# A change to a kernel

A Trainium2 kernel in Tile. Each change is traced through the code before it is run; then its result is given, and at the end why.

## The inputs

From the reference program:

~~~python
kernel_name = 'mk_gnn_resnorm_d4_gnn_r16_9bc49c'
~~~

The reference program's inputs, by name, type and shape:

~~~text
x: float32 [3125, 128]
src: int32 [50000]
dst: int32 [50000]
edge_attr_128: float32 [50000, 128]
edge_weight: float32 [50000]
L0_gnn_W1: float32 [128, 128]
L0_gnn_b1: float32 [128]
L0_gnn_W2: float32 [128, 128]
L0_gnn_b2: float32 [128]
L0_gnn_W3: float32 [128, 128]
L0_gnn_b3: float32 [128]
L1_gnn_weight_l: float32 [128, 128]
L1_gnn_weight_r: float32 [128, 128]
L1_gnn_att: float32 [1, 4, 32]
L1_gnn_bias: float32 [128]
L2_gnn_W_f: float32 [384, 128]
L2_gnn_b_f: float32 [128]
L2_gnn_W_s: float32 [384, 128]
L2_gnn_b_s: float32 [128]
L3_gnn_conv_W: float32 [10, 128, 128]
L3_gnn_conv_b: float32 [10, 128]
L3_gnn_ln_g: float32 [10, 128]
L3_gnn_ln_b: float32 [10, 128]
L3_gnn_res_W: float32 [128, 128]
L3_gnn_res_b: float32 [128]
L3_gnn_res_g: float32 [128]
L3_gnn_res_beta: float32 [128]
~~~

## The kernel

This version passes the check below. Parts that the changes do not touch are left out, as marked.

~~~python
import math
from contextlib import ExitStack
import concourse.bass as bass
import concourse.tile as tile
from concourse import mybir
from concourse._compat import with_exitstack
from concourse.masks import make_identity
F32 = mybir.dt.float32
I32 = mybir.dt.int32
BF16 = mybir.dt.bfloat16
AF = mybir.ActivationFunctionType
OP = mybir.AluOpType
# ... lines 13 to 15 left out
P = 128
D = 128
# ... lines 18 to 22 left out
CK = 5
# ... lines 24 to 30 left out
WIN = 5
SIDE = 4
WHOLE = (6, 12, 18, 24)
WHOLE_TILES = CK * len(WHOLE)
# ... lines 35 to 44 left out
def tile_gnn_stack(ctx: ExitStack, tc: tile.TileContext, a: dict, out: bass.AP):
# ... lines 46 to 48 left out
    NT = NP // P
# ... lines 50 to 96 left out
        nc.vector.scalar_tensor_tensor(at, src, float(BW), dst, op0=OP.mult, op1=OP.add)
# ... lines 98 to 106 left out
    def load_nodes(queue=nc.sync):
        queue.dma_start(x, a["x"].rearrange("(t p) d -> p t d", p=P))
# ... lines 109 to 128 left out
        at = (g % ROWS) * G
        return [held[name][:, at:at + G] for name in names]
    def follow(ins, before):
        tc.add_manual_dep(ins.ins, before.ins.name, ORDER, reason="their order")
    class InOrder:
        def __init__(self, engine):
            self.engine, self.last = engine, None
        def __getattr__(self, name):
            def issue(*args, **kwargs):
                ins = getattr(self.engine, name)(*args, **kwargs)
                if self.last:
                    follow(ins, self.last)
                self.last = ins
                return ins
            return issue
# ... lines 144 to 170 left out
    NS = NCH // SC
# ... lines 172 to 277 left out
                before = b3.tile([P, KC], F32, name="before")
# ... lines 279 to 298 left out
                    at = b3.tile([P, KC], I32, name="at")
# ... lines 300 to 321 left out
    class SortedEdges:
# ... lines 323 to 343 left out
            at = scratch.tile([P, KT, 2], I32, name="at")
# ... lines 345 to 358 left out
        def prepare(self, scratch, ps, ve):
            def tile(name, dtype=F32):
                return scratch.tile([P, KT, 2, P], dtype, name=name)
# ... lines 362 to 365 left out
            for k in range(KT):
# ... lines 367 to 381 left out
                nc.scalar.activation(self.place[:, c], twice(0), AF.Copy)
                nc.scalar.activation(self.low[:, c], twice(1), AF.Copy)
# ... lines 384 to 387 left out
                rest = scratch.tile([P, P], F32, name="rest", bufs=2)
                for i in range(3):
                    ve.tensor_copy(self.parts[:, i, c], of[:, :, None].to_broadcast([P, P, 2]))
                    if i < 2:
                        ve.tensor_sub(rest, of, self.parts[:, i, c, 0])
                        of = rest
# ... lines 394 to 423 left out
        def build(self, strips, pool, ps, adj, use, ready):
# ... lines 425 to 427 left out
            strip, steps, turns, M = {}, [], 0.0, NT * WIN
            for g, (c0, n) in enumerate(chunks):
                place, heavy = hot.pop(g)
                for s0 in range(c0, c0 + n, SIDE):
# ... lines 432 to 441 left out
                    lanes.scalar.activation(
                        strip[b][:, :, d0:d0 + m * WIN].rearrange("p t (c d) -> p t c d", d=WIN),
                        side[:, :m * M].rearrange("p (c t d) -> p t c d", t=NT, d=WIN), AF.Copy)
# ... lines 445 to 452 left out
                    if last:
                        k = strip[b][:, :, :min(N - b * BW, BW)]
                        nc.sync.dma_start(adj.bank(b)[:, :, :k.shape[2]], k)
                        steps.append(use(b, k))
                        turns = min(turns, 0.0) - 2.5
                    turns += 1.25
                    while turns >= 1.0 and steps:
                        turns -= 1.0
                        if next(steps[0], self) is self:
                            steps.pop(0)
                    if not steps:
# ... lines 464 to 466 left out
            for left in steps:
# ... lines 468 to 494 left out
    def transposed_x(pool, ps, xT=None):
# ... lines 496 to 505 left out
    class Lanes:
        def free(self):
            self.tensor, self.vector, self.scalar = nc.tensor, nc.vector, nc.scalar
        def pin(self):
            self.tensor, self.vector, self.scalar = map(InOrder, (nc.tensor, nc.vector, nc.scalar))
    lanes = Lanes()
    lanes.free()
    class Convolutions:
        def __init__(self, one, ps, adj, xs, po=3, aggT=None):
# ... lines 515 to 518 left out
        def pieces(self, stream, hold, resident, queue=None):
            self.stream, self.hold, self.queue = stream, hold, queue or nc.sync
            self.keeps = [(b, j) for j in reversed(range(NT // CK)) for b in range(NBK)][:resident]
            self.kept = {} if queue else {k: self.load(hold, *k) for k in self.keeps}
        def load(self, pool, b, j):
            k = pool.tile([P, CK, BW], F32, name=f"adj{b}_{j}" if pool is self.hold else "adj_k")
            w = min(BW, N - b * BW)
            after_writers(self.queue.dma_start(k[:, :, :w], self.adj.bank(b)[:, j * CK:(j + 1) * CK, :w]),
# ... lines 527 to 543 left out
        def sums(self, xs, b, w, done, strip=None, begin=0):
# ... lines 545 to 562 left out
            else:
                lanes.scalar.activation(self.aggT[:, c0:c1], acc[:, :c1 - c0], AF.Copy)
# ... lines 565 to 597 left out
    def l0_layers(one, rows, ps, conv, next_layer=None):
# ... lines 599 to 630 left out
    def l0_sorted(edges, adj, attention):
# ... lines 632 to 635 left out
        ):
# ... lines 637 to 653 left out
            ):
                load_nodes(nc.scalar)
                conv.xs[0] = hold.tile([P, NT, D], F32, name="xs0")
                conv.pieces(stream, hold, 6, InOrder(nc.sync))
# ... lines 658 to 662 left out
    def l1():
# ... lines 664 to 667 left out
        ):
# ... lines 669 to 690 left out
            with (
                tc.tile_pool(name="l1_ps_e", bufs=1, space=PSUM) as ps_e,
                tc.tile_pool(name="l1_ps_s", bufs=2, space=PSUM) as ps_s,
            ):
                held = {}
                for g in range(NG):
# ... lines 697 to 703 left out
                    same = two.tile([P, KC, G], F32, name="same")
                    other = two.tile([P, KC, G], F32, name="other")
                    for j in range(KC):
                        nc.vector.tensor_scalar(same[:, j, :], drow, cols.dst_f[:, c0 + j:c0 + j + 1], None,
                                                op0=OP.is_equal)
                        nc.scalar.activation(other[:, j, :], same[:, j, :], AF.Copy, bias=-BIG, scale=BIG)
# ... lines 710 to 773 left out
    def l2():
# ... lines 775 to 778 left out
        ):
# ... lines 780 to 793 left out
            with tc.tile_pool(name="l2_ps0", bufs=2, space=PSUM) as ps:
                xT = transposed_x(one, ps)
                for t in range(NT):
# ... lines 797 to 800 left out
                    nc.scalar.activation(h[:, 1], pp[:, 1], AF.Copy)
                    for r, tab in enumerate((to_dst, to_src)):
                        nc.sync.dma_start(tab[t * P:(t + 1) * P, :].rearrange("p (s d) -> p s d", d=D), h[:, r])
            with (
                tc.tile_pool(name="l2_ps_z", bufs=2, space=PSUM) as ps_z,
                tc.tile_pool(name="l2_ps_s", bufs=2, space=PSUM) as ps_s,
# ... lines 807 to 818 left out
                    zj = ahead.tile([P, KC, 2 * D], F32, name="zj")
# ... lines 820 to 822 left out
                    same = two.tile([P, KC, G], F32, name="same")
# ... lines 824 to 853 left out
    def moments(pool, t, ve, ac, eps):
# ... lines 855 to 859 left out
        ac.activation(rs[:, 1:2], mv[:, 1:2], AF.Ln, bias=eps)
        ac.activation(rs[:, 0:1], rs[:, 1:2], AF.Exp, scale=-0.5)
# ... lines 862 to 870 left out
    def three_parts(to, of):
        for i in range(3):
            last = nc.scalar.activation(to[:, i], of, AF.Copy)
# ... lines 874 to 876 left out
    def first_of(s):
        return nc.values_load(first_i[0:1, s:s + 1], engines=(mybir.EngineType.SP,), min_val=0,
# ... lines 879 to 883 left out
    class Attention:
# ... lines 885 to 946 left out
            nc.sync.dma_start(self.bias, bass.AP(tensor=v.tensor, offset=v.offset, ap=[[0, P], [1, D]]))
        def tables(self, pool, ps, t0, t1):
            n = t1 - t0
            def to(table):
                return table[t0 * P:t1 * P]
            nc.scalar.dma_start(to(self.before).rearrange("(t p) d -> p t d", p=P), x[:, t0:t1, :])
            pt = ps.tile([P, 512], F32, name="side", bufs=3).rearrange("p (t c) -> p t c", c=P)
            for t in range(n):
                nc.tensor.transpose(pt[:, t, :], x[:, t0 + t, :], ident)
            xT = pool.tile([P, 4, P], F32, name="xT", bufs=1)
            nc.scalar.activation(xT[:, :n], pt[:, :n], AF.Copy)
            r = pool.tile([P, 4, D], F32, name="r", bufs=2)
            parts = pool.tile([P, 4, 3, D], BF16, name="parts", bufs=2)
            for u in range(0, n, 2):
                m = min(2, n - u)
                pp = ps.tile([P, 512], F32, name="side", bufs=3).rearrange("p (t c) -> p t c", c=2 * D)
                for i in range(m):
                    nc.tensor.matmul(pp[:, i, :], xT[:, u + i, :], self.wlr, start=True, stop=True)
                nc.scalar.activation(r[:, u:u + m], pp[:, :m, D:], AF.Copy)
                rest, of = pool.tile([P, 2, D], F32, name="rest", bufs=2), pp[:, :m, :D]
                for i in range(3):
                    self.evict = nc.scalar.activation(parts[:, u:u + m, i], of, AF.Copy)
                    if i < 2:
                        nc.vector.tensor_sub(rest[:, :m], of, parts[:, u:u + m, i])
                        of = rest[:, :m]
            nc.scalar.dma_start(to(self.right).rearrange("(t p) d -> p t d", p=P), r[:, :n])
            nc.scalar.dma_start(to(self.left).rearrange("(t p) a d -> p t a d", p=P), parts[:, :n])
    class Gated:
        def __init__(self):
            self.to_dst = dram.tile([NP + P, 3, 2 * D], BF16, name="s2_to_dst")
            self.to_src = dram.tile([NP, 2 * D], F32, name="s2_to_src")
            self.local = dram.tile([NCH * P], BF16, name="s2_local")
            self.after = dram.tile([NP + P, D], F32, name="s2_after")
        def load(self, pool, ve, sp):
            def tile(name, shape, dtype=F32):
                t = pool.tile(shape, dtype, name=name)
                setattr(self, name, t)
                return t
            tile("b", [P, 2, 2, D])
            ve.memset(self.b, 0.0)
            ve.memset(tile("ones", [P, P]), 1.0)
            ve.memset(tile("eps", [P, 1]), EPS)
            zero = self.b.rearrange("p r s d -> p (r s d)")[:, :3 * D]
            sp.dma_start(self.to_dst[NP:].rearrange("p a b -> p (a b)"), zero.bitcast(BF16))
            sp.dma_start(self.after[NP - P:NP], zero[:, :D])
            sp.dma_start(self.before[NP:], zero[:, :D])
            tile("w", [D, 2, 2, D])
            tile("w_edge", [D, 2, D])
            for s, n in enumerate("fs"):
                sp.dma_start(self.w[:, :, s, :], a["L2_gnn_W_" + n][:2 * D].rearrange("(r k) d -> k r d", k=D))
                sp.dma_start(self.w_edge[:, s, :], a["L2_gnn_W_" + n][2 * D:])
                v = a["L2_gnn_b_" + n]
                sp.dma_start(self.b[0:1, :, s, :], bass.AP(tensor=v.tensor, offset=v.offset,
                                                           ap=[[0, 1], [0, 2], [1, D]]))
            sp.dma_start(tile("src_i", [P, NCH], I32), a["src_c"])
            sp.dma_start(tile("dst_i", [P, NCH], I32), a["dst_c"])
            sp.dma_start(tile("origin_i", [1, NCH], I32), a["dst_c"][0:1, :])
            tile("dl", [P, NCH])
            tile("third", [P, 1])
            tile("threes", [P, FEW])
            nc.gpsimd.iota(self.threes, pattern=[[3, FEW]], base=3, channel_multiplier=0,
                           allow_small_or_imprecise_dtypes=True)
        def prepare(self, ve):
            ve.tensor_scalar_mul(self.w[:, :, 0, :], self.w[:, :, 0, :], -1.0)
            ve.tensor_scalar_mul(self.w_edge[:, 0, :], self.w_edge[:, 0, :], -1.0)
            ve.tensor_scalar_mul(self.b[:, :, 0, :], self.b[:, :, 0, :], -1.0)
            ve.tensor_tensor(self.dl.rearrange("p (s c) -> p s c", c=SC),
                             self.dst_i.rearrange("p (s c) -> p s c", c=SC),
                             first_f[:, :NS, None].to_broadcast([P, NS, SC]), op=OP.subtract)
            ve.tensor_scalar(self.origin_i, self.origin_i, float(N - 1), 3.0, op0=OP.min, op1=OP.mult)
            ve.scalar_tensor_tensor(self.threes, self.threes, 0.0, iota_p.to_broadcast([P, FEW]), op0=OP.add,
                                    op1=OP.is_le, accum_out=self.third)
        def load_places(self, pool, sp):
            self.by_stretch = pool.tile([NS, SE], I32, name="by_stretch")
            sp.dma_start(self.by_stretch, a["dst_r"].rearrange("(s e) -> s e", e=SE))
            self.origin = pool.tile([NS, len(BLOCKS)], F32, name="origin")
            self.lrow = pool.tile([NS, SE], BF16, name="lrow")
        def places(self, ve, queue):
            for b, (c0, n) in enumerate(BLOCKS):
                ve.tensor_scalar_min(self.origin[:, b:b + 1], self.by_stretch[:, c0 * P:c0 * P + 1], float(N - 1))
# ... lines 1027 to 1033 stand in the diff
            for q in range(m):
                pe.transpose(ps[:, q * P:(q + 1) * P], x[:, u + q, :], ident)
            xT = pool.tile([D, 2 * P], F32, name="xT", bufs=3)
            ac.activation(xT[:, :m * P], ps[:, :m * P], AF.Copy)
            yield
            ps = room()
            for q in range(m):
# ... lines 1041 to 1047 stand in the diff
            ps = room()
            pe.matmul(ps[:, :w], self.ones, self.b.rearrange("p r s d -> p (r s d)")[:, :w],
                      start=True, stop=False, skip_group_check=True)
            for q in range(m):
                pe.matmul(ps[:, q * 2 * D:(q + 1) * 2 * D], xT[:, q * P:(q + 1) * P],
# ... lines 1053 to 1059 stand in the diff
                if i < 2:
                    ve.tensor_sub(rest, of, parts[:, :, i])
                    of = rest
                    yield
            queue.dma_start(self.to_dst[u * P:(u + m) * P].rearrange("(t p) i d -> p t i d", p=P), parts)
    def l1_sorted(at, gated, keep):
        right, left, before, after, local, logits = at.right, at.left, at.before, at.after, at.local, at.logits
        fresh, src_o, dl, att, bias, apart, step = (at.fresh, at.src_o, at.dl, at.att, at.bias, at.apart, at.step)
        with (
            tc.tile_pool(name="s1", bufs=1) as one,
            tc.tile_pool(name="s1_rows", bufs=2) as two,
            tc.tile_pool(name="s1_ahead", bufs=3) as ahead,
        ):
            eps = one.tile([P, 1], F32, name="eps")
            nc.vector.memset(eps, EPS)
            gated.pool, gated.before = one, after
            with (
                tc.tile_pool(name="s1_ps_z", bufs=3, space=PSUM) as ps_z,
                tc.tile_pool(name="s1_ps_e", bufs=2, space=PSUM) as ps_e,
                tc.tile_pool(name="s1_ps_s", bufs=1, space=PSUM) as ps_s,
                tc.tile_pool(name="s1_ps_w", bufs=1, space=PSUM) as ps_w,
            ):
                tables = nc.scalar.preload_act_table_set("natural_log_exp_and_others")
                follow(tables, at.evict)
                pe_, ve, ac, sp = map(InOrder, (nc.tensor, nc.vector, nc.scalar, nc.sync))
                ac.last = tables
                iota_ps = ps_w.tile([P, P], F32, name="iota_ps")
                ve.tensor_copy(iota_ps, iota_f)
                st = [{} for _ in range(NS)]
                def load(s):
                    t = st[s]
                    t["first"] = first_of(s)
                    t["hl"] = two.tile([P, 3, D], BF16, name="hl")
                    sp.dma_start(t["hl"], left[bass.ds(t["first"], P)])
                    t["drow"] = two.tile([P, SE], BF16, name="drow")
                    sp.dma_start(t["drow"], bass.AP(tensor=local.tensor, offset=local.offset + s * SE,
                                                    ap=[[0, P], [1, SE]]))
                    t["xj"] = one.tile([P, SC, D], F32, name="xj", bufs=6)
                    for c in range(SC):
                        gather(t["xj"][:, c, :], right, src_o, s * SC + c)
                def select(s):
                    t = st[s]
                    t["of_node"] = two.tile([P, SE], BF16, name="of_node")
                    ve.tensor_scalar(t["of_node"], t["drow"], iota_p, None, op0=OP.is_equal)
                def inputs(s, b):
                    t, (c0, n) = st[s], BLOCKS[b]
                    t["zT", b] = zT = ps_z.tile([D, 4 * P], F32, name="zT")
                    for c in range(n):
                        pe_.matmul(zT[:, c * P:(c + 1) * P], t["xj"][:, c0 + c, :], ident, is_transpose=True,
                                   start=(c == 0), stop=False, skip_group_check=True)
                    for i in range(3):
                        pe_.matmul(zT[:, :n * P], t["hl"][:, i, :], t["of_node"][:, c0 * P:(c0 + n) * P],
                                   start=False, stop=(i == 2), skip_group_check=True)
                    t["leaky", b] = leaky = ahead.tile([D, 4 * P], F32, name="leaky")
                    ac.activation(leaky[:, :n * P], zT[:, :n * P], AF.Copy, scale=SLOPE)
                def positive(s, b):
                    t, n = st[s], BLOCKS[b][1]
                    leaky = t["leaky", b]
                    ve.tensor_max(leaky[:, :n * P], t.pop(("zT", b))[:, :n * P], leaky[:, :n * P])
                def logit(s, b):
                    t, (c0, n) = st[s], BLOCKS[b]
                    e = ps_e.tile([HEADS, 4 * P], F32, name="e")
                    pe_.matmul(e[:, :n * P], att, t.pop(("leaky", b))[:, :n * P], start=True, stop=True)
                    if b == 0:
                        t["e"] = two.tile([HEADS, P, SC], F32, name="logit")
                    ac.activation(t["e"][:, :, c0:c0 + n].rearrange("h p c -> h c p"),
                                  e[:, :n * P].rearrange("h (c p) -> h c p", p=P), AF.Copy)
                def keep_logits(s):
                    sp.dma_start(logits[:, NEAR + s * SE:NEAR + (s + 1) * SE],
                                 st[s]["e"].rearrange("h p c -> h (p c)"))
                def neighbours(s):
                    t = st[s]
                    t["xw"] = two.tile([P, D], F32, name="xw")
                    sp.dma_start(t["xw"], before[bass.ds(t["first"], P)])
                    t["near"] = two.tile([P, HEADS, SPAN], F32, name="near")
                    sp.dma_start(t["near"], bass.AP(
                        tensor=logits.tensor, offset=logits.offset + s * SE,
                        ap=[[SC, P], [2 * NEAR + NCH * P, HEADS], [1, SPAN]]))
                def place(s, b):
                    t, (c0, n) = st[s], BLOCKS[b]
# ... lines 1140 to 1144 left out
                def weights(s):
# ... lines 1146 to 1158 left out
                    ac.activation(w.rearrange("p c h -> p h c"), top, AF.Exp)
# ... lines 1160 to 1182 left out
                def rows(s):
# ... lines 1184 to 1195 left out
                    moments(two, t, ve, ac, eps)
                def finish(s):
                    sp.dma_start(after[bass.ds(st[s]["first"], P)], normalized(two, st[s], ve))
                    st[s] = {"agg": st[s]["agg"]}
                def fetch(j):
                    sp.dma_start(x[:, j * CK:(j + 1) * CK, :],
                                 after[j * CK * P:(j + 1) * CK * P].rearrange("(t p) d -> p t d", p=P))
                NK = len(BLOCKS)
                load(0)
                select(0)
                made = []
                pairs = {(NS - 9 + i, 0): i for i in range(7)}
                pairs.update({(NS - 1, 1): 7, (NS - 1, 3): 8, (NS, 1): 9})
                assert len(pairs) * 2 == WHOLE_TILES and NS - 9 > WHOLE[0] + 2 and NS - 1 > WHOLE[-1] + 2
                assert all(CK * sum(c + 2 < s for c in WHOLE) >= 2 * i + 2 for (s, b), i in pairs.items())
                def room():
                    return ps_z.tile([D, 4 * P], F32, name="zT")
                for s in range(NS + 4):
                    for b in range(NK):
                        if b == 0 and s + 1 < NS:
                            load(s + 1)
                        if s < NS:
                            inputs(s, b)
                        r, q = divmod(s * NK + b - 2, NK)
                        if 0 <= r < NS:
                            logit(r, q)
                        if b == 0 and 0 <= s - 3 < NS:
                            for q in range(NK):
                                messages(s - 3, q)
                            carry(s - 3)
                        if b == 1:
                            if 0 <= s - 1 < NS:
                                keep_logits(s - 1)
                            if 0 <= s - 3 < NS:
                                add_up(s - 3)
                            if s + 1 < NS:
                                select(s + 1)
                            if 0 <= s - 2 < NS:
                                for q in range(NK):
                                    place(s - 2, q)
                        if b == 2:
                            if 0 <= s - 2 < NS:
                                neighbours(s - 2)
                            if 0 <= s - 3 < NS:
                                rows(s - 3)
                        if b == 3:
                            if 0 <= s - 2 < NS:
                                weights(s - 2)
                            if 0 <= s - 3 < NS:
                                finish(s - 3)
                            if s - 2 in WHOLE:
                                fetch(WHOLE.index(s - 2))
                            if s == 1:
                                gated.load(keep, ve, sp)
                            if s == 3:
                                gated.prepare(ve)
                                gated.load_places(one, sp)
                            if s == 5:
                                gated.places(ve, sp)
                        if s < NS:
                            positive(s, b)
                        if (s, b) in pairs:
                            made.append(gated.steps(2 * pairs[s, b], room, pe_, ve, ac, ac))
                        made = [g for g in made if next(g, made) is not made]
                assert not made
            nc.sync.dma_start(x[:, WHOLE_TILES:, :], after[WHOLE_TILES * P:NP].rearrange("(t p) d -> p t d", p=P))
    def l2_sorted(conv, gated):
        with (
            tc.tile_pool(name="s2_adj", bufs=3) as stream,
            tc.tile_pool(name="s2", bufs=1) as one,
            tc.tile_pool(name="s2_rows", bufs=2) as two,
            tc.tile_pool(name="s2_zj", bufs=3) as zj,
        ):
            preparation = tc.tile_pool(name="s2_prep", bufs=1)
            prep = preparation.__enter__()
            to_dst, to_src, local = gated.to_dst, gated.to_src, gated.local
            before, after, src_i, dl, origin_i, third, w2, eps = (getattr(gated, n) for n in (
                "before", "after", "src_i", "dl", "origin_i", "third", "w_edge", "eps"))
            gated.pool = prep
            apart = one.tile([P, P], F32, name="apart")
# ... lines 1276 to 1283 stand in the diff
            preparation.__exit__(None, None, None)
            with (
                tc.tile_pool(name="s2_ahead", bufs=3) as ahead,
                tc.tile_pool(name="s2_ps_z", bufs=3, space=PSUM) as ps_z,
                tc.tile_pool(name="s2_ps_s", bufs=1, space=PSUM) as ps_s,
            ):
                tables = nc.scalar.preload_act_table_set("natural_log_exp_and_others")
                follow(tables, evict)
                pe_, ve, ac, sp = map(InOrder, (nc.tensor, nc.vector, nc.scalar, nc.sync))
                ac.last = tables
                iota_ps = ps_s.tile([P, P], F32, name="iota_ps")
                ve.tensor_copy(iota_ps, iota_f)
                st = [{} for _ in range(NS)]
                rows_of = to_dst.rearrange("n i d -> (n i) d")
                NK = len(BLOCKS)
                def load(s):
                    t = st[s]
                    t["first"] = first_of(s)
                    t["xw"] = two.tile([P, D], F32, name="xw")
                    sp.dma_start(t["xw"], before[bass.ds(t["first"], P)])
                    t["zj"] = zj.tile([P, SC, 2 * D], F32, name="zj")
                    for j in range(SC):
                        gather(t["zj"][:, j, :], to_src, src_i, s * SC + j)
                def load_block(s, b):
                    t, (j0, n) = st[s], BLOCKS[b]
                    e0 = s * SE + j0 * P
                    origin = nc.values_load(origin_i[0:1, s * SC + j0:s * SC + j0 + 1], engines=(mybir.EngineType.SP,),
                                            min_val=0, max_val=3 * (N - 1),
                                            skip_runtime_bounds_check_because="a destination")
                    t["td", b] = td = ahead.tile([3 * FEW, 2 * D], BF16, name="td", bufs=6)
                    sp.dma_start(td, rows_of[bass.ds(origin, 3 * FEW)])
                    t["eaT", b] = eaT = ahead.tile([D, 4 * P], F32, name="eaT", bufs=5)
                    sp.dma_start(eaT[:, :n * P], a["ea_t"][:, e0:e0 + n * P])
                def load_places(s):
                    st[s]["drow"] = drow = two.tile([3 * FEW, SE], BF16, name="drow", bufs=1)
                    sp.dma_start(drow, bass.AP(tensor=local.tensor, offset=local.offset + s * SE,
                                               ap=[[0, 3 * FEW], [1, SE]]))
                def select(s):
                    t = st[s]
                    t["of_node"] = of_node = two.tile([3 * FEW, SE], BF16, name="of_node")
                    ve.tensor_scalar(of_node, t.pop("drow"), third[:3 * FEW], None, op0=OP.is_equal)
                def products(s, b):
                    t, (j0, n) = st[s], BLOCKS[b]
                    eaT, td = t.pop(("eaT", b)), t.pop(("td", b))
                    t["pz", b] = pz = ps_z.tile([P, 4, 2 * D], F32, name="pz")
                    for j in range(n):
                        e = slice(j * P, (j + 1) * P)
                        pe_.matmul(pz[:, j, :], eaT[:, e], w2.rearrange("k s d -> k (s d)"),
                                   start=True, stop=False)
                        pe_.matmul(pz[:, j, :], t["of_node"][:, (j0 + j) * P:(j0 + j + 1) * P], td, start=False, stop=True)
                def soften(s, b):
                    t, (j0, n) = st[s], BLOCKS[b]
                    t["z", b] = z = ahead.tile([P, 4, 2 * D], F32, name="z")
                    ve.tensor_add(z[:, :n], t["pz", b][:, :n], t["zj"][:, j0:j0 + n])
                    t["soft", b] = soft = ahead.tile([P, 4, 2 * D], F32, name="soft")
                    ac.activation(soft[:, :n], z[:, :n], AF.Abs)
                def soften_more(s, b):
                    n = BLOCKS[b][1]
                    soft = st[s].pop(("soft", b))
                    ac.activation(soft[:, :n], soft[:, :n], AF.Exp, scale=-1.0)
                    ac.activation(st[s]["pz", b][:, :n], soft[:, :n], AF.Ln, bias=1.0)
                def gate_core(s, b):
                    t, n = st[s], BLOCKS[b][1]
                    z, soft = t.pop(("z", b)), t["pz", b]
                    t["gate", b] = gate = ahead.tile([P, 4, D], F32, name="gate")
                    ve.scalar_tensor_tensor(gate[:, :n], z[:, :n, :D], 0.0, soft[:, :n, :D], op0=OP.max, op1=OP.add)
                    ac.activation(gate[:, :n], gate[:, :n], AF.Exp, scale=-1.0)
                    ve.scalar_tensor_tensor(soft[:, :n, D:], z[:, :n, D:], 0.0, soft[:, :n, D:],
                                            op0=OP.max, op1=OP.add)
                def messages(s, b):
                    t, (j0, n) = st[s], BLOCKS[b]
                    if b == 0:
                        t["msg"] = two.tile([P, SC, D], F32, name="msg")
                    ve.tensor_mul(t["msg"][:, j0:j0 + n], t.pop(("gate", b))[:, :n],
                                  t.pop(("pz", b))[:, :n, D:])
                def place(s, b):
                    t, (j0, n) = st[s], BLOCKS[b]
                    if b == 0:
                        t["of_edge"] = two.tile([P, SC, P], F32, name="of_edge")
                    ve.tensor_tensor(
# ... lines 1364 to 1376 left out
                def rows(s):
                    t = st[s]
                    t["agg"] = agg = two.tile([P, D], F32, name="agg")
                    ac.activation(agg, t["sums"], AF.Copy)
                    t["u"] = u = two.tile([P, D], F32, name="u")
                    ve.scalar_tensor_tensor(u, t["xw"], 2.0, t["sums"], op0=OP.mult, op1=OP.add)
                    moments(two, t, ve, ac, eps)
# ... lines 1384 to 1391 left out
                def scale(j):
                    for q in range(j * CK, (j + 1) * CK):
                        ac.activation(conv.xs[0][:, q, :], x[:, q, :], AF.Copy, scale=dinv[:, q:q + 1])
# ... lines 1395 to 1406 left out
                def add_unit(n):
# ... lines 1408 to 1411 left out
                    else:
                        ac.activation(to, acc, AF.Copy)
                FIRST = WHOLE[0] + 1
                steps = [(s, b) for s in range(NS) for b in range(NK)]
                load_places(0)
                load(0)
                for k in range(4):
                    load_block(*steps[k])
# ... lines 1420 to 1422 left out
                for k in range(len(steps) + NK):
# ... lines 1424 to 1430 left out
                    if k + 4 < len(steps):
                        load_block(*steps[k + 4])
                    if b == 0 and s + 1 < NS:
                        load(s + 1)
                    if k + 1 < len(steps):
                        products(*steps[k + 1])
                    if b == 0 and s - 1 - FIRST in sums_of:
                        unit(s - 1 - FIRST, room, range(3, CK))
                    if b == 1 and s:
                        add_up(s - 1)
                    if k < len(steps):
                        soften(s, b)
                    if 0 <= k - 1 < len(steps):
                        gate_core(*steps[k - 1])
                    if k < len(steps):
# ... lines 1446 to 1452 left out
                    if 0 <= k - 1 < len(steps):
                        messages(*steps[k - 1])
# ... lines 1455 to 1460 left out
                    if b == 3 and FIRST <= s < NS:
                        room = ps_s.tile([P, 512], F32, name="sums")
                        unit(s - FIRST, room, range(3))
# ... lines 1464 to 1539 left out
    with (
        tc.tile_pool(name="front", bufs=1, side="right") as scratch,
        tc.tile_pool(name="front_ps", bufs=1, space=PSUM) as ps,
    ):
        ve = InOrder(nc.vector)
# ... lines 1545 to 1548 left out
    with tc.If(flag == 1) as sorted_edges:
        adj = Stored()
        with tc.tile_pool(name="early", bufs=1) as early:
            attention, gated = Attention(early), Gated()
            l0_sorted(edges, adj, attention)
            gated_pool = tc.tile_pool(name="gated", bufs=1, side="right")
            l1_sorted(attention, gated, gated_pool.__enter__())
        with tc.tile_pool(name="l3_first", bufs=1) as first:
            aggT = edges.data.rearrange("p i c two -> p (i c two)").bitcast(F32)
            conv = Convolutions(first, None, adj, [first.tile([P, NT, D], F32, name="xs0"), None], aggT=aggT)
            l2_sorted(conv, gated)
# ... lines 1560 to 1599 left out
~~~

## The check

Each version is built for the chip and then run in the instruction-level simulator with its race detector on. The run must end, and the outputs must be finite and agree with the reference within bounds. A version can fail by a data race, a semaphore race, a deadlock, NaN or inf, wrong values, a read of memory that it has not written, or a refusal by the build. The simulator fills memory that was never written with NaN and refuses most reads of bytes that still belong to an earlier tile. Tile gives a tile its slot at its first write; tiles of one tag take their slots in the order in which the code first writes them, while other ready work may be reordered; a deadlock over slots is found when the kernel is built.

## Change 1, to the kernel above

~~~diff
--- before.py
+++ after.py
@@ -1027,7 +1027,7 @@
                 ve.tensor_scalar(self.lrow[:, c0 * P:(c0 + n) * P], self.by_stretch[:, c0 * P:(c0 + n) * P],
                                  self.origin[:, b:b + 1], None, op0=OP.subtract)
             queue.dma_start(self.local.rearrange("(s e) -> s e", e=SE), self.lrow)
-        def steps(self, u, room, pe, ve, ac, queue):
+        def steps(self, u, room, pe, ve, ac, queue, rows_on_vector=False):
             m = min(2, NT - u)
             w, pool = m * 2 * D, self.pool
             ps = room()
@@ -1041,7 +1041,10 @@
                 pe.matmul(ps[:, q * 2 * D:(q + 1) * 2 * D], xT[:, q * P:(q + 1) * P],
                           self.w[:, 1].rearrange("k s d -> k (s d)"), start=True, stop=True)
             row = pool.tile([P, 2 * 2 * D], F32, name="row", bufs=2)
-            ac.activation(row[:, :w], ps[:, :w], AF.Copy)
+            if rows_on_vector:
+                ve.tensor_copy(row[:, :w], ps[:, :w])
+            else:
+                ac.activation(row[:, :w], ps[:, :w], AF.Copy)
             queue.dma_start(self.to_src[u * P:(u + m) * P, :].rearrange("(t p) d -> p t d", p=P),
                             row[:, :w].rearrange("p (t d) -> p t d", t=m))
             yield
@@ -1053,7 +1056,7 @@
                           self.w[:, 0].rearrange("k s d -> k (s d)"), start=False, stop=(q == m - 1),
                           skip_group_check=True)
             parts = pool.tile([P, 2, 3, 2 * D], BF16, name="parts", bufs=3)[:, :m]
-            rest = pool.tile([P, 2, 2 * D], F32, name="rest", bufs=2)[:, :m]
+            rest = pool.tile([P, 2, 2 * D], F32, name="rest", bufs=3 if rows_on_vector else 2)[:, :m]
             of = ps[:, :w].rearrange("p (t d) -> p t d", t=m)
             for i in range(3):
                 self.evict = ac.activation(parts[:, :, i], of, AF.Copy)
@@ -1276,8 +1279,9 @@
             step = one.tile([P, NS], F32, name="step")
             window_shifts(apart, step, nc.vector)
             with tc.tile_pool(name="s2_ps0", bufs=6, space=PSUM) as ps:
-                made = [gated.steps(u, lambda: ps.tile([P, 512], F32, name="room"), nc.tensor, nc.vector,
-                                    nc.scalar, nc.sync) for u in range(WHOLE_TILES, NT, 2)]
+                engines = [InOrder(e) for e in (nc.tensor, nc.vector, nc.scalar, nc.sync)]
+                made = [gated.steps(u, lambda: ps.tile([P, 512], F32, name="room"), *engines, rows_on_vector=True)
+                        for u in range(WHOLE_TILES, NT, 2)]
                 while made:
                     made = [g for g in made if next(g, made) is not made]
                 evict = gated.evict
~~~

### Trace

1. The hunks in order.
 - Hunk 1: `steps` gets a last parameter, `rows_on_vector=False`.
 - Hunk 2: the eviction of the `to_src` product from `ps` (PSUM) into `row` goes to `ve.tensor_copy` when the flag is true, otherwise it stays `ac.activation`.
 - Hunk 3: tag `rest`, shape [P, 2, 256] F32, has 3 slots when the flag is true, otherwise 2.
 - Hunk 4: in `l2_sorted` four bare engines become `engines`, a list of `InOrder` wrappers shared by all generators, with the flag set. Touched: pool `s2_prep` (tags `xT`, `row`, `parts`, `rest`) and pool `s2_ps0` (tag `room`, 6 slots).

2. Call forms. The signature is `steps(self, u, room, pe, ve, ac, queue, rows_on_vector=False)`. The new call passes `u`, a lambda, then four unpacked wrappers in the order tensor, vector, scalar, sync, then the keyword. They land on `pe, ve, ac, queue`. The other caller, `gated.steps(2 * pairs[s, b], room, pe_, ve, ac, ac)`, leaves the flag false, so `l1_sorted` keeps its activation and its two `rest` slots. `InOrder.__getattr__` forwards `transpose`, `matmul`, `activation`, `tensor_copy`, `tensor_sub` and `dma_start`, and returns `ins`, so `self.evict` still holds an instruction that `follow` can take.

3. How many generators run? `range(WHOLE_TILES, NT, 2)` with `WHOLE_TILES` = 5*4 = 20. NT is `NP // P`, and NP itself is in a line left out. In `build`, `M = NT * WIN`, and `side[:, :m * M]` holds up to SIDE = 4 chunks. If `side` is one bank of 512 floats, then 4*5*NT <= 512 gives NT <= 25. The adjacency is read in groups of CK = 5 over `NT // CK`, and `x[:, WHOLE_TILES:, :]` is not empty, so 25 fits. Then u = 20, 22, 24, with m = 2, 2, 1. Call them G1, G2, G3.

4. Program order by hand. Each generator has segments A (transposes, `xT`), B (`row`), C (`parts` i=0, `rest`), D (i=1), E (i=2 and the DMA). The comprehension runs `next` once per generator per pass. The order is A1 A2 A3, B1 B2 B3, C1 C2 C3, D1 D2 D3, E1 E2 E3. The wrappers now make this order binding on each engine, so any slot that is freed only by a later instruction of the same engine would close a cycle.

5. `rest` is the tag to test. Its first write is the vector subtraction in C, and its last read is the scalar activation with i=2 in E. With two slots, C3's subtraction would need E1's activation. That activation follows D1's subtraction, which the wrapper puts after C3's. That would be a cycle. The changed line gives `bufs=3 if rows_on_vector else 2`, so three generators have a slot each and C3 waits for nobody. The third buffer matches the order; a fourth generator would break it, but step 3 gives three.

6. `xT` has 3 slots: written in A, last read by C's matmuls. Three tiles, three slots, no reuse. `parts` also has 3 slots and has one tile per generator. No reuse there either.

7. `row` has 2 slots. B3's copy takes the slot of B1 once B1's `queue.dma_start(self.to_src...)` has finished. That DMA needs only B1's copy, and it is first in the sync chain: row1, row2, row3, then parts1, parts2, parts3. Does B1's DMA depend on anything later than B3? It does not. The copy waits for a real completion and then runs.

8. `room` has 6 slots and 9 tiles. A1 to A3 take slots 0 to 2, B1 to B3 take 3 to 5, and C1 to C3 take 0 to 2 again. C1's first matmul needs A1's activation to have drained slot 0. The scalar chain begins with A1, A2, A3, all ahead of every C activation, and needs only the A transposes. B's copies release slots 3 to 5, which no one takes again. The tensor chain A, B, C therefore advances: B1 needs `xT` of A1, from the scalar engine, which waits only on tensor work before B1.

9. Cross-engine chains in full. Vector: copies B1..B3, subtractions C1..C3, then D1..D3. Scalar: A1..A3, C1..C3, D1..D3, E1..E3. Subtraction C1 needs activation C1, which needs matmuls C1. Activation D1 needs subtraction C1. Subtraction D1 needs activation D1. Activation E1 needs subtraction D1. Every arrow points forward in the order of step 4, so there is no cycle. Work issued before on these engines, such as `window_shifts(apart, step, nc.vector)`, precedes these instructions in the code.

10. The new operand. `ve.tensor_copy(row[:, :w], ps[:, :w])` reads one F32 PSUM tensor and writes SBUF F32. The Trainium skill's PSUM page lets VectorE read PSUM at element alignment, with at most one tensor input there. Widths: w = 512 for m = 2, exactly one bank; w = 256 for m = 1. The matmuls of B fill q = 0..m-1 columns of 256, so all of `ps[:, :w]` is written before the read. B's matmuls both use `start=True, stop=True` on disjoint columns and add nothing, so clearing the bits of the bank costs no data.

11. Bank conflicts. B's bank is now read by vector alone. While B's copy runs, other engines work on other tiles, which lie in other banks. In C the scalar reads `ps` into `parts[:, :, 0]`, and the subtraction reads the same bank and that part, so the read after write orders the two readers. A1's bank passes from scalar to tensor through the slot release. Tile supplies those waits, and the manual order edges remove none.

12. Values. The copy and the Copy activation give the same fp32 numbers. In D, `rest` is both input and output of the subtraction, at equal element positions, after the activation that reads it has produced `parts[:, :, 1]`. E reads the updated remainder. G3 uses the `[:, :m]` slices consistently.

13. Space. `rest` grows by 2*256*4 = 2048 bytes. `s2_prep` holds 3 KiB of `xT`, 4 of `row`, 9 of `parts` and 6 of `rest`: 22 KiB. It exits before `s2_ahead` opens, whose `td`, `eaT`, `z`, `soft` and `gate` take 3 + 10 + 12 + 12 + 6 = 43 KiB over the same four pools. The peak is the later pool's.

14. Handover. `evict = gated.evict` is E3's last activation, now also last on the scalar chain. `follow(tables, evict)` points back to it. The later `map(InOrder, ...)` makes new chains and adds no edge backward. The `to_src` and `to_dst` DMAs remain on sync with the same source and destination, so gathers meet the same tracked writers.

15. Weighing. No printed line yields a fault. The riskiest access is C3's write of `rest` under the fixed order, closed by `bufs=3 if rows_on_vector else 2` with three generators. What remains is that the value of NT is inferred rather than printed. The forecast is that the version passes.

Verdict before the run: it passes the check (chance of passing: 92 in 100).

### Result

The version passed the check.

## Why change 1 passed

A near version deadlocked:

~~~text
DeadlockException: Deadlock detected!
Tile rest_9819 (needed by I-9821, InstTensorTensor from kernel.py::138) is waiting for a slot of tag 'rest' (without tag= or offset=, a tile's tag is its name) of pool 's2_prep' (bufs=2); all of that tag's slots are held by rest_9804, rest_9812.
Tile zj_10305 (needed by I-10308, InstDMACopy from kernel.py::160) is waiting for a slot of tag 'zj' (without tag= or offset=, a tile's tag is its name) of pool 's2_zj' (bufs=3); all of that tag's slots are held by zj_10108, zj_9855, zj_9951.
If the tiles on a line above must be live at the same time, raise bufs= for their tag or give some of them another tag.
[cut]
~~~

From that version to this one:

~~~diff
--- before.py
+++ after.py
@@ -1057,5 +1057,5 @@
                           skip_group_check=True)
             parts = pool.tile([P, 2, 3, 2 * D], BF16, name="parts", bufs=3)[:, :m]
-            rest = pool.tile([P, 2, 2 * D], F32, name="rest", bufs=2)[:, :m]
+            rest = pool.tile([P, 2, 2 * D], F32, name="rest", bufs=3 if rows_on_vector else 2)[:, :m]
             of = ps[:, :w].rearrange("p (t d) -> p t d", t=m)
             for i in range(3):
~~~

The fragile place is the tag `rest`. The generators run in turns through `made = [g for g in made if next(g, made) is not made]`, so all of them write `rest` before any reaches its last read, the activation with `i = 2`.

`engines = [InOrder(e) ...]` fixes that order on each engine. With two slots, the third generator's first `ve.tensor_sub(rest, of, parts[:, :, i])` waits for the first generator's last activation. That activation needs the first generator's second subtraction, which `follow` puts behind the waiting one on the vector engine.

`bufs=3 if rows_on_vector else 2` gives each of the three generators its own slot. The near version differs only there. Its message names an `InstTensorTensor` needing `rest_9819`, while `rest_9804` and `rest_9812` hold both slots of that tag in `s2_prep`. The `zj` wait in the same message is likely a consequence, since that work comes later.

The kernel before the change had two slots and passed: its bare engines let Tile move ready work ahead of the blocked subtraction. The rule comes from the code and the message: under a forced engine order, a slot must not be freed only by work behind its waiter.

On a chip. No chip run of this version is shown, and a pass in the simulator leaves that open.

The trace in hindsight. The forecast was right, for the right cause. Step 5 decided it: it derived the two-slot cycle that the near version's message shows. The sizes in step 13 recount to 22 KiB for the four tags of `steps` and 43 KiB for the later pool.

Step 3 rested on a left-out line and a guess that `side` is one bank. The result settles the part that matters: the message needs at least three `rest` tiles at once, and a fourth generator would have deadlocked with three slots. So there are three.

To carry over. When interleaved generators are moved from bare engines to forced in-order ones, count for each tag how many tiles are written before the first is last read, and check that no slot's release stands behind its waiter, directly or through other engines.
